# A change to a kernel

A Trainium2 kernel in Tile. Each change is traced through the code before it is run; then its result is given, and at the end why.

## The reference

~~~python
import numpy as np
import jax
import jax.numpy as jnp
def _softmax(x, axis=-1):
    return jax.nn.softmax(x, axis=axis)
def _gelu(x):
    return jax.nn.gelu(x, approximate=True)
def _silu(x):
    return jax.nn.silu(x)
def _sigmoid(x):
    return jax.nn.sigmoid(x)
def _layernorm(x, axis=-1, eps=1e-05):
    m = jnp.mean(x, axis=axis, keepdims=True)
    v = jnp.var(x, axis=axis, keepdims=True)
    return (x - m) / jnp.sqrt(v + eps)
def _scatter_add(tgt, idx, src, axis=0):
    return tgt.at[idx].add(src)
def _segment_sum(src, seg, n):
    return jax.ops.segment_sum(src, seg, n)
kernel_name = 'mk_adaln_d1_jaxref_r4_ba4b26'
def setup_inputs(seed: int=0):
    np.random.seed(seed)
    _w = jnp.asarray
    def _L0_attn_setup():
        import jax, jax.numpy as jnp
        import numpy as np
        NUM_HEADS = 16
        key = jax.random.key(seed)
        k1, k2, k3, k4 = jax.random.split(key, 4)
        B, N, D = (4, 512, 256)
        inputs = jax.random.normal(k1, (B, N, D), dtype=jnp.float32)
        w_in = jax.random.normal(k2, (3 * D, D), dtype=jnp.float32) * D ** (-0.5)
        w_out = jax.random.normal(k3, (D, D), dtype=jnp.float32) * D ** (-0.5)
        b_out = jax.random.normal(k4, (D,), dtype=jnp.float32) * 0.02
        return {'inputs': inputs, 'w_in': w_in, 'w_out': w_out, 'b_out': b_out}
    _L0_attn_in = _L0_attn_setup()
    def _L0_ffn_setup():
        import jax, jax.numpy as jnp
        import numpy as np
        DIM = 256
        def _reference_tuple_inner(x, W_r, W_k, W_v, mu_r, mu_k):
            B, T, C = x.shape
            x_prev = jnp.concatenate([jnp.zeros((B, 1, C), x.dtype), x[:, :-1, :]], axis=1)
            xr = mu_r * x + (1.0 - mu_r) * x_prev
            xk = mu_k * x + (1.0 - mu_k) * x_prev
            r = jax.nn.sigmoid(jnp.einsum('btc,dc->btd', xr, W_r))
            k = jnp.einsum('btc,dc->btd', xk, W_k)
            k_act = jnp.square(jax.nn.relu(k))
            out = r * jnp.einsum('btc,dc->btd', k_act, W_v)
            new_state = x[:, -1, :]
            return (out, new_state)
        key = jax.random.key(seed)
        ks = jax.random.split(key, 6)
        B, T, C = (8, 512, DIM)
        x = jax.random.normal(ks[0], (B, T, C), dtype=jnp.float32)
        s = 1.0 / np.sqrt(C)
        W_r = jax.random.uniform(ks[1], (C, C), jnp.float32, -s, s)
        W_k = jax.random.uniform(ks[2], (C, C), jnp.float32, -s, s)
        W_v = jax.random.uniform(ks[3], (C, C), jnp.float32, -s, s)
        mu_r = jax.random.uniform(ks[4], (C,), jnp.float32)
        mu_k = jax.random.uniform(ks[5], (C,), jnp.float32)
        return {'x': x, 'W_r': W_r, 'W_k': W_k, 'W_v': W_v, 'mu_r': mu_r, 'mu_k': mu_k}
    _L0_ffn_in = _L0_ffn_setup()
    _L0_c = _w((lambda *s: np.random.randn(*s).astype(np.float32) * 0.05)(8, 256))
    _L0_wmod = _w((lambda *s: np.random.randn(*s).astype(np.float32) * 0.05)(256, 6 * 256) * 256 ** (-0.5))
    _d = {'L0_attn_inputs': _L0_attn_in['inputs'], 'L0_attn_w_in': _L0_attn_in['w_in'], 'L0_attn_w_out': _L0_attn_in['w_out'], 'L0_attn_b_out': _L0_attn_in['b_out'], 'L0_ffn_W_r': _L0_ffn_in['W_r'], 'L0_ffn_W_k': _L0_ffn_in['W_k'], 'L0_ffn_W_v': _L0_ffn_in['W_v'], 'L0_ffn_mu_r': _L0_ffn_in['mu_r'], 'L0_ffn_mu_k': _L0_ffn_in['mu_k'], 'L0_c': _L0_c, 'L0_wmod': _L0_wmod}
    _x0 = _d['L0_attn_inputs']
    _d['L0_attn_inputs'] = jax.random.normal(jax.random.fold_in(jax.random.key(seed), 1), (8, 1024, 256), dtype=_x0.dtype)
    del _x0
    return _d
def reference(L0_attn_inputs, L0_attn_w_in, L0_attn_w_out, L0_attn_b_out, L0_ffn_W_r, L0_ffn_W_k, L0_ffn_W_v, L0_ffn_mu_r, L0_ffn_mu_k, L0_c, L0_wmod):
    def _L0_attn_ref(inputs, w_in, w_out, b_out):
        import jax, jax.numpy as jnp
        import numpy as np
        NUM_HEADS = 16
        B, N, D = inputs.shape
        H = NUM_HEADS
        Hd = D // H
        qkv = jnp.einsum('bnd,ed->bne', inputs, w_in)
        q, k, v = jnp.split(qkv, 3, axis=-1)
        q = q.reshape(B, N, H, Hd).transpose(0, 2, 1, 3)
        k = k.reshape(B, N, H, Hd).transpose(0, 2, 1, 3)
        v = v.reshape(B, N, H, Hd).transpose(0, 2, 1, 3)
        scores = jnp.einsum('bhqd,bhkd->bhqk', q, k) * Hd ** (-0.5)
        causal = jnp.triu(jnp.ones((N, N), dtype=bool), k=1)
        scores = jnp.where(causal, -jnp.inf, scores)
        attn = jax.nn.softmax(scores, axis=-1)
        out = jnp.einsum('bhqk,bhkd->bhqd', attn, v)
        out = out.transpose(0, 2, 1, 3).reshape(B, N, D)
        return jnp.einsum('bnd,ed->bne', out, w_out) + b_out
    def _L0_ffn_ref(x, W_r, W_k, W_v, mu_r, mu_k):
        import jax, jax.numpy as jnp
        import numpy as np
        DIM = 256
        def _reference_tuple_inner(x, W_r, W_k, W_v, mu_r, mu_k):
            B, T, C = x.shape
            x_prev = jnp.concatenate([jnp.zeros((B, 1, C), x.dtype), x[:, :-1, :]], axis=1)
            xr = mu_r * x + (1.0 - mu_r) * x_prev
            xk = mu_k * x + (1.0 - mu_k) * x_prev
            r = jax.nn.sigmoid(jnp.einsum('btc,dc->btd', xr, W_r))
            k = jnp.einsum('btc,dc->btd', xk, W_k)
            k_act = jnp.square(jax.nn.relu(k))
            out = r * jnp.einsum('btc,dc->btd', k_act, W_v)
            new_state = x[:, -1, :]
            return (out, new_state)
        return _reference_tuple_inner(x, W_r, W_k, W_v, mu_r, mu_k)[0]
    x = L0_attn_inputs
    mod = (_silu(L0_c) @ L0_wmod).reshape(L0_c.shape[0], 6, 1, -1)
    sa, ca, ga, sb, cb, gb = (mod[:, 0], mod[:, 1], mod[:, 2], mod[:, 3], mod[:, 4], mod[:, 5])
    ga = (2 * (ga >= 0) - 1) * jnp.maximum(jnp.abs(ga), 0.25)
    gb = (2 * (gb >= 0) - 1) * jnp.maximum(jnp.abs(gb), 0.25)
    h = _layernorm(x, axis=-1) * (1 + ca) + sa
    x = x + ga * _L0_attn_ref(h, L0_attn_w_in, L0_attn_w_out, L0_attn_b_out)
    h = _layernorm(x, axis=-1) * (1 + cb) + sb
    x = x + gb * _L0_ffn_ref(h, L0_ffn_W_r, L0_ffn_W_k, L0_ffn_W_v, L0_ffn_mu_r, L0_ffn_mu_k)
    return x
_drawn_inputs = setup_inputs
def setup_inputs(seed=0):
    import zlib
    import numpy as np
    out = dict(_drawn_inputs(seed))
    spreads = {}
    factors = {'L0_attn_b_out': 25.454,
     'L0_ffn_W_r': 8.0,
     'L0_ffn_W_k': 3.02,
     'L0_ffn_W_v': 2.769,
     'L0_ffn_mu_r': 8.0,
     'L0_ffn_mu_k': 5.006}
    for name, (base, spread) in spreads.items():
        noise = np.random.default_rng([zlib.crc32(name.encode()), seed]).standard_normal(out[name].shape)
        drawn = base * np.exp(spread * noise) if base else spread * noise
        out[name] = jnp.asarray(drawn.astype(out[name].dtype))
    for name, factor in factors.items():
        out[name] = (out[name] * factor).astype(out[name].dtype)
    return out
~~~

## The kernel

This version passes the check below. Lines that stand in the diff are not repeated here, as marked.

~~~python
from contextlib import ExitStack
# ... lines 2 to 8 stand in the diff
ALU = mybir.AluOpType
AX = mybir.AxisListType
PSUM = bass.MemoryType.PSUM
P = 128
B, N, D = 8, 1024, 256
H, HD = 16, 16
DC = D // P
CW = 512
NC = N // CW
NT = CW // P
# ... lines 19 to 39 stand in the diff
    tc: tile.TileContext,
    x: bass.AP,
    wqk: bass.AP,
    wv: bass.AP,
    wo: bass.AP,
    b_out: bass.AP,
    w_r: bass.AP,
    w_k: bass.AP,
    w_v: bass.AP,
    mu_r: bass.AP,
    mu_k: bass.AP,
    cT: bass.AP,
    wmod: bass.AP,
    out: bass.AP,
):
# ... lines 55 to 80 stand in the diff
        nc.sync.dma_start(
            wgate[:, :, n, :],
            wmod[:, k * D : (k + 1) * D].rearrange("(c p) e -> p c e", p=P),
        )
    wo_sb = load(wo, D, "wo_sb")
    wr_sb = load(w_r, D, "wr_sb")
    wk_sb = load(w_k, D, "wk_sb")
    wfv_sb = load(w_v, D, "wfv_sb")
    mus = const.tile([P, 2, DC], F32, tag="mus", name="mus")
    for n, mu in enumerate((mu_r, mu_k)):
        nc.sync.dma_start(mus[:, n, :], mu.rearrange("(c p) -> p c", p=P))
    b_bc = const.tile([P, D], F32, tag="b_bc", name="b_bc")
# ... lines 93 to 111 stand in the diff
        for f in range(DC):
            at = (n * DC + f) * B
            for c in range(DC):
                nc.tensor.matmul(
                    pm[:, at : at + B],
                    wm[:, c, f * P : (f + 1) * P],
                    scT[:, c, :],
                    start=(c == 0),
                    stop=(c == DC - 1),
                )
    nc.vector.tensor_copy(modT.rearrange("p k f b -> p (k f b)"), pm[:, : 4 * DC * B])
# ... lines 123 to 470 stand in the diff
    L0_attn_w_out,
    L0_attn_b_out,
    L0_ffn_W_r,
    L0_ffn_W_k,
    L0_ffn_W_v,
    L0_ffn_mu_r,
    L0_ffn_mu_k,
    L0_c,
    L0_wmod,
):
    import numpy as np
    import concourse.bacc as bacc
    from concourse.bass_utils import run_bass_kernel_spmd
    w_in = np.asarray(L0_attn_w_in)
    qk = np.zeros((2, H, ST, D), w_in.dtype)
    qk[:, :, :HD] = w_in[: 2 * D].reshape(2, H, HD, D)
    given = {
        "x": L0_attn_inputs,
        "wqk": qk.reshape(2 * H * ST, D).T,
        "wv": w_in[2 * D :].T,
        "wo": np.asarray(L0_attn_w_out).T,
        "b_out": L0_attn_b_out,
        "w_r": np.asarray(L0_ffn_W_r).T,
        "w_k": np.asarray(L0_ffn_W_k).T,
        "w_v": np.asarray(L0_ffn_W_v).T,
        "mu_r": L0_ffn_mu_r,
        "mu_k": L0_ffn_mu_k,
        "cT": np.asarray(L0_c).T,
        "wmod": L0_wmod,
    }
    nc = bacc.Bacc("TRN2", target_bir_lowering=False, num_devices=1)
    arrays, args = {}, []
    for name, a in given.items():
        a = np.ascontiguousarray(a)
        arrays[f"in_{name}"] = a
        args.append(
            nc.dram_tensor(
                f"in_{name}", a.shape, mybir.dt.from_np(a.dtype), kind="ExternalInput"
            ).ap()
        )
    args.append(nc.dram_tensor("out_0", (B, N, D), F32, kind="ExternalOutput").ap())
    with tile.TileContext(nc) as tc:
        adaln_block(tc, *args)
    r = run_bass_kernel_spmd(nc, [arrays], core_ids=[0])
    return r.results[0]["out_0"]
~~~

## The check

Each version is built for the chip and then run in the instruction-level simulator with its race detector on. The run must end, and the outputs must be finite and agree with the reference within bounds. A version can fail by a data race, a semaphore race, a deadlock, NaN or inf, wrong values, a read of memory that it has not written, or a refusal by the build. The simulator fills memory that was never written with NaN and refuses most reads of bytes that still belong to an earlier tile. Tile gives a tile its slot at its first write; tiles of one tag take their slots in the order in which the code first writes them, while other ready work may be reordered; a deadlock over slots is found when the kernel is built.

## Change 1, to the kernel above

~~~diff
--- before.py
+++ after.py
@@ -2,7 +2,7 @@
 import concourse.bass as bass
 import concourse.tile as tile
 from concourse import mybir
-from concourse.masks import make_causal_mask, make_identity
+from concourse.masks import make_identity
 from concourse._compat import with_exitstack
 F32 = mybir.dt.float32
 AF = mybir.ActivationFunctionType
@@ -19,21 +19,17 @@
 HG = 4
 NG = H // HG
 ST = 32
+AUG = HD + 1
 EPS = 1e-5
 SCALE = HD**-0.5
 MASKED = -1e30
-def merge(main, fill):
-    done = 0
-    for n, step in enumerate(main):
-        step()
-        upto = (n + 1) * len(fill) // len(main)
-        while done < upto:
-            fill[done]()
-            done += 1
-    for step in fill[done:]:
-        step()
-def part(steps, n, of):
-    return steps[n * len(steps) // of : (n + 1) * len(steps) // of]
+LOWEST = -3e38
+KEPT = 2 * NG
+STEPS = (
+    [(0, i, True) for i in range(NT)]
+    + [(1, i, False) for i in range(NT)]
+    + [(1, i, True) for i in range(NT)]
+)
 @with_exitstack
 def adaln_block(
     ctx: ExitStack,
@@ -55,26 +51,35 @@
     nc = tc.nc
     const = ctx.enter_context(tc.tile_pool(name="const", bufs=1))
     sb = ctx.enter_context(tc.tile_pool(name="sb", bufs=1))
-    psp = ctx.enter_context(tc.tile_pool(name="psp", bufs=3, space=PSUM))
-    pso = ctx.enter_context(tc.tile_pool(name="pso", bufs=2, space=PSUM))
-    def ps(name):
-        return psp.tile([P, 1024], F32, tag="ps", name=name)
-    stages = [(b, c) for b in range(B) for c in range(NC)]
-    S = [dict() for _ in stages]
-    def load_x(s):
-        b, c = stages[s]
-        S[s]["x"] = sb.tile([P, NT, D], F32, tag="x", bufs=4, name=f"x{s}")
-        nc.sync.dma_start(
-            S[s]["x"],
-            x[b, c * CW : (c + 1) * CW, :].rearrange("(t p) d -> p t d", p=P),
-        )
-    load_x(0)
+    ps_t = ctx.enter_context(tc.tile_pool(name="ps_t", bufs=2, space=PSUM))
+    ps_s = ctx.enter_context(tc.tile_pool(name="ps_s", bufs=1, space=PSUM))
+    ps_o = ctx.enter_context(tc.tile_pool(name="ps_o", bufs=1, space=PSUM))
+    ps_f = ctx.enter_context(tc.tile_pool(name="ps_f", bufs=1, space=PSUM))
+    def bank(name):
+        return ps_f.tile([P, CW], F32, tag="f", name=name)
+    A = {(b, c): {} for b in range(B) for c in range(NC)}
+    G = [dict() for _ in range(B)]
+    U = [dict() for _ in range(B * NG)]
+    def tokens(ap, b, c):
+        return ap[b, c * CW : (c + 1) * CW, :].rearrange("(t p) d -> p t d", p=P)
+    def load_xa(b, c):
+        A[b, c]["xa"] = sb.tile([P, NT, D], F32, tag="xa", name=f"xa{b}_{c}")
+        nc.sync.dma_start(A[b, c]["xa"], tokens(x, b, c))
+    load_xa(0, 0)
     def load(ap, cols, name):
         t = const.tile([P, DC, cols], F32, tag=name, name=name)
         nc.sync.dma_start(t, ap.rearrange("(c p) e -> p c e", p=P))
         return t
     scT = load(cT, B, "scT")
-    wqk_sb = load(wqk, 2 * NG * P, "wqk_sb")
+    wqk_sb = const.tile([P, DC, 2 * D], F32, tag="wqk_sb", name="wqk_sb")
+    for c in range(DC):
+        padded = sb.tile([P, 2 * H, ST], F32, tag="h", bufs=2, name=f"padded{c}")
+        nc.sync.dma_start(
+            padded, wqk[c * P : (c + 1) * P, :].rearrange("p (h e) -> p h e", e=ST)
+        )
+        nc.vector.tensor_copy(
+            wqk_sb[:, c, :].rearrange("p (h e) -> p h e", e=HD), padded[:, :, :HD]
+        )
     wv_sb = load(wv, D, "wv_sb")
     wgate = const.tile([P, DC, 2, D], F32, tag="wgate", name="wgate")
     for n, k in enumerate((2, 5)):
@@ -93,19 +98,41 @@
     nc.sync.dma_start(b_bc, b_out.partition_broadcast(P))
     ident = const.tile([P, P], F32, tag="ident", name="ident")
     make_identity(nc, ident)
-    mask = const.tile([P, P], F32, tag="mask", name="mask")
-    make_causal_mask(nc, mask, MASKED)
+    mask = const.tile([P, CW], F32, tag="mask", name="mask")
+    nc.gpsimd.memset(mask, 0.0)
+    nc.gpsimd.affine_select(
+        out=mask[:, CW - P :],
+        in_=mask[:, CW - P :],
+        pattern=[[-1, P]],
+        compare_op=ALU.is_ge,
+        fill=MASKED,
+        base=0,
+        channel_multiplier=1,
+    )
     m_half = const.tile([P, NT], F32, tag="m_half", name="m_half")
     nc.gpsimd.memset(m_half, -0.5)
-    imus = const.tile([P, 2, DC], F32, tag="imus", name="imus")
-    nc.vector.tensor_scalar(imus, mus, -1.0, 1.0, ALU.mult, ALU.add)
+    q_of, k_of = [], []
+    for u in range(KEPT):
+        q_of.append(const.tile([P, N], F32, tag=f"q{u}", name=f"q{u}"))
+        k_of.append(const.tile([P, N], F32, tag=f"k{u}", name=f"k{u}"))
+        (nc.vector if u % 2 else nc.gpsimd).memset(k_of[u], 1.0)
+    v_of = []
+    for n in range(2 * NC):
+        v_of.append(const.tile([P, NT, H, ST], F32, tag=f"v{n}", name=f"v{n}"))
+        (nc.vector if n % 2 else nc.gpsimd).memset(
+            v_of[n].rearrange("p t h e -> p (t h e)"), 1.0
+        )
+    def v_tile(b, i):
+        return v_of[(b * NC + i // NT) % (2 * NC)][:, i % NT]
     modT = const.tile([P, 4, DC, B], F32, tag="modT", name="modT")
     sg = const.tile([P, DC, B], F32, tag="sg", name="sg")
-    nc.scalar.activation(sg, scT, AF.Sigmoid)
+    nc.scalar.activation(sg, scT, AF.Exp, scale=-1.0)
+    nc.vector.tensor_scalar_add(sg, sg, 1.0)
+    nc.vector.reciprocal(sg, sg)
     nc.vector.tensor_mul(scT, scT, sg)
-    pm = ps("pm")
+    pm = bank("pm")
     for n, k in enumerate((0, 1, 3, 4)):
-        wm = sb.tile([P, DC, D], F32, tag="hT", name=f"wm{n}")
+        wm = sb.tile([P, DC, D], F32, tag="h", bufs=2, name=f"wm{n}")
         nc.sync.dma_start(
             wm, wmod[:, k * D : (k + 1) * D].rearrange("(c p) e -> p c e", p=P)
         )
@@ -123,348 +150,420 @@
     for n in (1, 3):
         nc.vector.tensor_scalar_add(modT[:, n], modT[:, n], 1.0)
     SHIFT_A, SCALE_A, SHIFT_B, SCALE_B = range(4)
-    G = [dict() for _ in range(B)]
     def gates(b):
-        scb = sb.tile([P, DC, P], F32, tag="scb", name=f"scb{b}")
+        scb = sb.tile([P, DC, P], F32, tag="sums", bufs=2, name=f"scb{b}")
         nc.gpsimd.tensor_copy(scb, scT[:, :, b : b + 1].to_broadcast([P, DC, P]))
-        pg = ps(f"pg{b}")
+        pg = bank(f"pg{b}")
         for c in range(DC):
             nc.tensor.matmul(
-                pg[:, : 2 * D],
+                pg,
                 scb[:, c, :],
                 wgate[:, c].rearrange("p n e -> p (n e)"),
                 start=(c == 0),
                 stop=(c == DC - 1),
             )
-        both = sb.tile([P, 2, 2 * D], F32, tag="ka", name=f"gates{b}")
+        both = sb.tile([P, 2, 2 * D], F32, tag="h", bufs=2, name=f"gates{b}")
         sign, gate = both[:, 0, :], both[:, 1, :]
-        nc.vector.tensor_scalar(sign, pg[:, : 2 * D], 0.0, 2.0, ALU.is_ge, ALU.mult)
-        nc.scalar.activation(gate, pg[:, : 2 * D], AF.Abs)
+        nc.vector.tensor_scalar(sign, pg, 0.0, 2.0, ALU.is_ge, ALU.mult)
+        nc.scalar.activation(gate, pg, AF.Abs)
         nc.gpsimd.tensor_scalar_max(gate, gate, 0.25)
         nc.vector.scalar_tensor_tensor(gate, sign, -1.0, gate, ALU.add, ALU.mult)
-        G[b]["wo"] = sb.tile([P, DC, D], F32, tag="wob", name=f"wob{b}")
-        G[b]["wv"] = sb.tile([P, DC, D], F32, tag="wvb", name=f"wvb{b}")
-        G[b]["bias"] = sb.tile([P, D], F32, tag="biasb", name=f"biasb{b}")
+        G[b]["wo"] = sb.tile([P, DC, D], F32, tag="wob", bufs=2, name=f"wob{b}")
+        G[b]["wv"] = sb.tile([P, DC, D], F32, tag="wvb", bufs=2, name=f"wvb{b}")
+        G[b]["bias"] = sb.tile([P, D], F32, tag="biasb", bufs=2, name=f"biasb{b}")
         for n, (to, of) in enumerate(((G[b]["wo"], wo_sb), (G[b]["wv"], wfv_sb))):
             for c in range(DC):
                 nc.gpsimd.tensor_mul(
                     to[:, c, :], of[:, c, :], gate[:, n * D : (n + 1) * D]
                 )
         nc.gpsimd.tensor_mul(G[b]["bias"], b_bc, gate[:, :D])
-    def layernorm(s, tag):
-        xt = S[s]["x"]
-        st = sb.tile([P, NT, 6], F32, tag="st", bufs=2, name=f"st{tag}{s}")
-        mv = sb.tile([P, NT, 2], F32, tag="mv", bufs=2, name=f"mv{tag}{s}")
-        rs = sb.tile([P, NT], F32, tag="rs", bufs=2, name=f"rs{tag}{s}")
+    def statistics(xt, S, tag):
+        st = sb.tile([P, NT, 6], F32, tag="st", bufs=2, name=f"st{tag}")
+        mv = sb.tile([P, NT, 2], F32, tag="mv", bufs=2, name=f"mv{tag}")
+        rs = sb.tile([P, NT], F32, tag="rs", bufs=2, name=f"rs{tag}")
         for t in range(NT):
             nc.vector.bn_stats(st[:, t, :], xt[:, t, :])
             nc.vector.bn_aggr(mv[:, t, :], st[:, t, :])
         nc.vector.tensor_scalar_add(rs, mv[:, :, 1], EPS)
         nc.gpsimd.tensor_tensor(rs, rs, m_half, ALU.pow)
-        h = sb.tile([P, NT, D], F32, tag="h", name=f"h{tag}{s}")
+        S["mv"], S["rs"] = mv, rs
+    def normalise(xt, S, tag):
+        h = sb.tile([P, NT, D], F32, tag="h", bufs=2, name=f"h{tag}")
         for t in range(NT):
             nc.vector.tensor_scalar(
                 h[:, t, :],
                 xt[:, t, :],
-                mv[:, t, 0:1],
-                rs[:, t : t + 1],
+                S["mv"][:, t, 0:1],
+                S["rs"][:, t : t + 1],
                 ALU.subtract,
                 ALU.mult,
             )
         return h
-    def transposed(h, to, b, shift, scale, name):
-        pt = ps(name)
-        for c in range(DC):
-            for t in range(NT):
-                nc.tensor.transpose(
-                    pt[:, c * CW + t * P : c * CW + (t + 1) * P],
-                    h[:, t, c * P : (c + 1) * P],
-                    ident,
-                )
-        for c in range(DC):
-            nc.scalar.activation(
-                to[c],
-                pt[:, c * CW : (c + 1) * CW],
-                AF.Identity,
-                bias=modT[:, shift, c, b : b + 1],
-                scale=modT[:, scale, c, b : b + 1],
+    def transposed(h, to, b, d, shift, scale, name):
+        pt = bank(name)
+        for t in range(NT):
+            nc.tensor.transpose(
+                pt[:, t * P : (t + 1) * P], h[:, t, d * P : (d + 1) * P], ident
             )
-    def prep(s):
-        b, c = stages[s]
-        A = S[s]
+        nc.scalar.activation(
+            to,
+            pt,
+            AF.Identity,
+            bias=modT[:, shift, d, b : b + 1],
+            scale=modT[:, scale, d, b : b + 1],
+        )
+    def rows(to, lhs, rhs, ts):
+        for n, t in enumerate(ts):
+            for d in range(DC):
+                nc.tensor.matmul(
+                    to[:, n * D : (n + 1) * D],
+                    lhs[:, d, t * P : (t + 1) * P],
+                    rhs[:, d, :],
+                    start=(d == 0),
+                    stop=(d == DC - 1),
+                )
+    def prep(b, c):
+        S = A[b, c]
+        def stats():
+            statistics(S["xa"], S, f"a{b}_{c}")
         def norm():
-            A["h"] = layernorm(s, "a")
-        def turn():
-            A["hT"] = sb.tile([P, DC, CW], F32, tag="hT", name=f"hT{s}")
-            to = [A["hT"][:, d, :] for d in range(DC)]
-            transposed(A["h"], to, b, SHIFT_A, SCALE_A, f"pta{s}")
-        def qk(g):
-            pq = ps(f"pq{s}_{g}")
-            for n in range(2):
-                at = (n * NG + g) * P
-                for d in range(DC):
-                    nc.tensor.matmul(
-                        pq[:, n * CW : (n + 1) * CW],
-                        wqk_sb[:, d, at : at + P],
-                        A["hT"][:, d, :],
-                        start=(d == 0),
-                        stop=(d == DC - 1),
+            S["h"] = normalise(S["xa"], S, f"a{b}_{c}")
+            nxt = b * NC + c + 1
+            if nxt < B * NC:
+                load_xa(nxt // NC, nxt % NC)
+        def turn(d):
+            if d == 0:
+                S["hT"] = sb.tile([P, DC, CW], F32, tag="hT", name=f"hT{b}_{c}")
+            transposed(S["h"], S["hT"][:, d, :], b, d, SHIFT_A, SCALE_A, f"pta{b}_{c}_{d}")
+        def qk(n, half):
+            pq = bank(f"pq{b}_{c}_{n}_{half}")
+            at = n * D + half * P
+            for d in range(DC):
+                nc.tensor.matmul(
+                    pq,
+                    wqk_sb[:, d, at : at + P],
+                    S["hT"][:, d, :],
+                    start=(d == 0),
+                    stop=(d == DC - 1),
+                )
+            w = sb.tile([P, CW], F32, tag="qk", bufs=2, name=f"qk{b}_{c}_{n}_{half}")
+            if n == 0:
+                nc.scalar.mul(w, pq, SCALE)
+            else:
+                nc.scalar.copy(w, pq)
+            for g2 in range(2):
+                to = (q_of, k_of)[n][(b * NG + 2 * half + g2) % KEPT]
+                for j in range(HG):
+                    nc.sync.dma_start(
+                        to[j * ST : j * ST + HD, c * CW : (c + 1) * CW],
+                        w[(g2 * HG + j) * HD : (g2 * HG + j + 1) * HD, :],
                     )
-            q = sb.tile([P, CW], F32, tag="q", bufs=2 * NG, name=f"q{s}_{g}")
-            k = sb.tile([P, CW], F32, tag="k", bufs=3 * NG, name=f"k{s}_{g}")
-            nc.scalar.mul(q, pq[:, :CW], SCALE)
-            nc.scalar.copy(k, pq[:, CW:])
-            A["q", g], A["k", g] = q, k
-        def v():
-            pv = ps(f"pv{s}")
-            for t in range(NT):
-                for d in range(DC):
-                    nc.tensor.matmul(
-                        pv[:, t * D : (t + 1) * D],
-                        A["hT"][:, d, t * P : (t + 1) * P],
-                        wv_sb[:, d, :],
-                        start=(d == 0),
-                        stop=(d == DC - 1),
-                    )
-            va = sb.tile([P, NT * H, ST], F32, tag="v", bufs=3, name=f"v{s}")
-            nc.gpsimd.memset(va[:, :, HD:], 1.0)
-            nc.vector.tensor_copy(
-                va[:, :, :HD], pv.rearrange("p (a e) -> p a e", e=HD)
+        def v(t0):
+            pv = bank(f"pv{b}_{c}_{t0}")
+            rows(pv, S["hT"], wv_sb, (t0, t0 + 1))
+            to = v_of[(b * NC + c) % (2 * NC)]
+            nc.scalar.copy(
+                to[:, t0 : t0 + 2, :, :HD],
+                pv.rearrange("p (t h e) -> p t h e", t=2, e=HD),
             )
-            A["v"] = va.rearrange("p (t h) e -> p t h e", h=H)
-        return [norm, turn, *[lambda g=g: qk(g) for g in range(NG)], v]
-    def scores(s, g, t):
-        b, c = stages[s]
-        A = S[s]
-        n = (c * NT + t + 1) * P
-        U = A["p", g, t] = {}
-        def products(to, j):
-            rows = slice(j * ST, j * ST + HD)
-            for kc in range(c + 1):
-                upto = min(CW, n - kc * CW)
+        return [
+            stats,
+            norm,
+            lambda: turn(0),
+            lambda: turn(1),
+            *[lambda n=n, half=half: qk(n, half) for half in range(2) for n in range(2)],
+            lambda: v(0),
+            lambda: v(2),
+        ]
+    def maxima(u, k, half):
+        c, i, diagonal = STEPS[k]
+        V = U[u]
+        q, kk = q_of[u % KEPT], k_of[u % KEPT]
+        t = NT - 1 - i if diagonal else i
+        n = (t + 1) * P if diagonal else CW
+        k0 = c * CW if diagonal else 0
+        q0 = c * CW + t * P
+        if ("max", c) not in V:
+            V["max", c] = sb.tile([P, HG * NT], F32, tag="max", bufs=3, name=f"max{u}_{c}")
+        mx = V["max", c]
+        js = (2 * half, 2 * half + 1)
+        pp = ps_s.tile([P, 2, CW], F32, tag="s", name=f"pp{u}_{k}_{half}")
+        def products():
+            for n2, j in enumerate(js):
+                rs = slice(j * ST, j * ST + HD)
                 nc.tensor.matmul(
-                    to[:, kc * CW : kc * CW + upto],
-                    A["q", g][rows, t * P : (t + 1) * P],
-                    S[s - c + kc]["k", g][rows, :upto],
+                    pp[:, n2, :n],
+                    q[rs, q0 : q0 + P],
+                    kk[rs, k0 : k0 + n],
                     start=True,
                     stop=True,
                 )
-        def exponentials(of, j):
-            w = sb.tile([P, NC * CW], F32, tag="p", bufs=9, name=f"p{s}_{g}_{t}_{j}")
-            nc.scalar.activation(w[:, :n], of[:, :n], AF.Exp, bias=U["max"][:, j : j + 1])
-            U[j] = w
-        def two_heads(j0):
-            pp = ps(f"pp{s}_{g}_{t}_{j0}").rearrange("p (j k) -> p j k", k=CW)
-            for j in range(2):
-                products(pp[:, j, :], j0 + j)
-            diag = pp[:, :, n - P : n]
-            nc.vector.tensor_add(
-                diag, diag, mask.unsqueeze(1).to_broadcast([P, 2, P])
+        def largest():
+            if not diagonal:
+                nc.vector.tensor_reduce(
+                    mx.rearrange("p (j t) -> p j t", t=NT)[:, js[0] : js[0] + 2, t],
+                    pp,
+                    AX.X,
+                    ALU.max,
+                )
+                return
+            for n2, j in enumerate(js):
+                to = mx[:, j * NT + t : j * NT + t + 1]
+                nc.vector.tensor_tensor_reduce(
+                    out=pp[:, n2, :n],
+                    in0=pp[:, n2, :n],
+                    in1=mask[:, CW - n :],
+                    scale=1.0,
+                    scalar=to if c else LOWEST,
+                    op0=ALU.add,
+                    op1=ALU.max,
+                    accum_out=to,
+                )
+        return products, largest
+    def subtract(u, c):
+        V = U[u]
+        pt = bank(f"pmx{u}_{c}")
+        nc.tensor.transpose(pt[: HG * NT, :P], V["max", c], ident)
+        row = sb.tile([HG * NT, P], F32, tag="mrow", bufs=2, name=f"mrow{u}_{c}")
+        nc.scalar.mul(row, pt[: HG * NT, :P], -1.0)
+        for j in range(HG):
+            nc.sync.dma_start(
+                q_of[u % KEPT][
+                    j * ST + HD : j * ST + AUG, c * CW : (c + 1) * CW
+                ].rearrange("o (t q) -> o t q", q=P),
+                row[j * NT : (j + 1) * NT, :],
             )
-            nc.vector.tensor_reduce(
-                U["max"][:, j0 : j0 + 2], pp[:, :, :n], AX.X, ALU.max, negate=True
+    def weights(u, k, half):
+        c, i, diagonal = STEPS[k]
+        V = U[u]
+        q, kk = q_of[u % KEPT], k_of[u % KEPT]
+        lo = i * P if diagonal else 0
+        k0 = (c * NT + i) * P if diagonal else i * P
+        js = (2 * half, 2 * half + 1)
+        pw = ps_t.tile([P, 2, CW], F32, tag="t", name=f"pw{u}_{k}_{half}")
+        def products():
+            for n2, j in enumerate(js):
+                rs = slice(j * ST, j * ST + AUG)
+                nc.tensor.matmul(
+                    pw[:, n2, lo:],
+                    kk[rs, k0 : k0 + P],
+                    q[rs, c * CW + lo : (c + 1) * CW],
+                    start=True,
+                    stop=True,
+                )
+        def exponentials():
+            w = sb.tile([P, 2, CW], F32, tag="w", bufs=5, name=f"w{u}_{k}_{half}")
+            nc.scalar.activation(w[:, :, lo:], pw[:, :, lo:], AF.Exp)
+            if diagonal:
+                nc.gpsimd.affine_select(
+                    out=w[:, :, lo : lo + P],
+                    in_=w[:, :, lo : lo + P],
+                    pattern=[[0, 2], [1, P]],
+                    compare_op=ALU.is_ge,
+                    fill=0.0,
+                    base=0,
+                    channel_multiplier=-1,
+                )
+            V["w", k, half] = w
+        return products, exponentials
+    def attend(u, k):
+        c, i, diagonal = STEPS[k]
+        V = U[u]
+        b, g = divmod(u, NG)
+        lo = i * P if diagonal else 0
+        kt = c * NT + i if diagonal else i
+        first, last = kt == 0, kt == (c + 1) * NT - 1
+        if first:
+            V["po", c] = ps_o.tile([P, CW], F32, tag="o", name=f"po{u}_{c}")
+        for half in range(2):
+            w = V.pop(("w", k, half))
+            for n2 in range(2):
+                j = 2 * half + n2
+                nc.tensor.matmul(
+                    V["po", c][j * ST : (j + 1) * ST, lo:],
+                    v_tile(b, kt)[:, g * HG + j, :],
+                    w[:, n2, lo:],
+                    start=first,
+                    stop=last,
+                )
+        if last:
+            V["o", c] = sb.tile([P, CW], F32, tag="o", name=f"o{u}_{c}")
+            nc.scalar.copy(V["o", c], V["po", c])
+    def divide(u, c):
+        V = U[u]
+        b, g = divmod(u, NG)
+        sums = sb.tile([P, CW], F32, tag="sums", bufs=2, name=f"sums{u}_{c}")
+        nc.vector.stream_shuffle(
+            sums, V["o", c], [HD + n % HD for n in range(ST)]
+        )
+        nc.vector.reciprocal(sums, sums)
+        nc.gpsimd.tensor_mul(sums, V["o", c], sums)
+        if g == 0:
+            A[b, c]["oT"] = sb.tile([P, DC, CW], F32, tag=f"oT{c}", name=f"oT{b}_{c}")
+        for j in range(HG):
+            at = (g % 2) * HG * HD + j * HD
+            nc.sync.dma_start(
+                A[b, c]["oT"][at : at + HD, g // 2, :], sums[j * ST : j * ST + HD, :]
             )
-            for j in range(2):
-                exponentials(pp[:, j, :], j0 + j)
-        def one_head(j):
-            pp = ps(f"pp{s}_{g}_{t}_{j}")
-            products(pp, j)
-            diag = pp[:, n - P : n]
-            nc.vector.tensor_add(diag, diag, mask)
-            nc.vector.tensor_reduce(
-                U["max"][:, j : j + 1], pp[:, :n], AX.X, ALU.max, negate=True
-            )
-            exponentials(pp, j)
-        def first():
-            U["max"] = sb.tile([P, HG], F32, tag="max", bufs=3, name=f"max{s}_{g}_{t}")
-        if n <= CW:
-            return [first, *[lambda j=j: two_heads(j) for j in range(0, HG, 2)]]
-        return [first, *[lambda j=j: one_head(j) for j in range(HG)]]
-    def attend(s, g, t):
-        b, c = stages[s]
-        A = S[s]
-        U = A["p", g, t]
-        last_i = c * NT + t
-        pairs = [range(i, min(i + 2, last_i + 1)) for i in range(0, last_i + 1, 2)]
-        def turn(n):
-            blocks = pairs[n]
-            pt = ps(f"pt{s}_{g}_{t}_{n}")
-            for m, i in enumerate(blocks):
-                for j in range(HG):
-                    at = (m * HG + j) * P
-                    nc.tensor.transpose(
-                        pt[:, at : at + P], U[j][:, i * P : (i + 1) * P], ident
-                    )
-            w = sb.tile([P, 2 * HG * P], F32, tag="w", bufs=3, name=f"w{s}_{g}_{t}_{n}")
-            upto = len(blocks) * HG * P
-            if n % 3 == 1:
-                nc.vector.tensor_copy(w[:, :upto], pt[:, :upto])
-            else:
-                nc.scalar.copy(w[:, :upto], pt[:, :upto])
-            U["w", n] = w
-        def values(n):
-            w = U.pop(("w", n))
-            for m, i in enumerate(pairs[n]):
-                for j in range(HG):
-                    at = (m * HG + j) * P
-                    nc.tensor.matmul(
-                        A["po", g][j * ST : (j + 1) * ST, t * P : (t + 1) * P],
-                        S[s - c + i // NT]["v"][:, i % NT, g * HG + j, :],
-                        w[:, at : at + P],
-                        start=(i == 0),
-                        stop=(i == last_i),
-                    )
-        def step(n):
-            if n == 0 and t == 0:
-                A["po", g] = pso.tile([P, CW], F32, tag="o", name=f"po{s}_{g}")
-            if n < len(pairs):
-                turn(n)
-            if n > 0:
-                values(n - 1)
-            if n == len(pairs) and t == NT - 1:
-                o = sb.tile([P, CW], F32, tag="o", bufs=6, name=f"o{s}_{g}")
-                nc.scalar.copy(o, A["po", g])
-                A["o", g] = o
-        return [lambda n=n: step(n) for n in range(len(pairs) + 1)]
-    def post(s):
-        b, c = stages[s]
-        A = S[s]
-        def divide(t0):
-            pt = ps(f"pd{s}_{t0}")
-            for t in range(2):
-                for g in range(NG):
-                    at = (t * NG + g) * P
-                    nc.tensor.transpose(
-                        pt[:, at : at + P],
-                        A["o", g][:, (t0 + t) * P : (t0 + t + 1) * P],
-                        ident,
-                    )
-            if t0 == 0:
-                A["on"] = sb.tile([P, NT, D], F32, tag="mix0", name=f"on{s}")
-            heads = pt.rearrange("p (a e) -> p a e", e=ST)
-            rc = sb.tile([P, 2 * H], F32, tag="rc", bufs=2, name=f"rc{s}_{t0}")
-            nc.vector.reciprocal(rc, heads[:, :, HD])
-            nc.vector.tensor_mul(
-                A["on"][:, t0 : t0 + 2, :].rearrange("p t (h e) -> p (t h) e", e=HD),
-                heads[:, :, :HD],
-                rc.unsqueeze(2).to_broadcast([P, 2 * H, HD]),
-            )
-        def project():
-            pt = ps(f"po{s}")
+    def post(b, c):
+        S = A[b, c]
+        before = {}
+        def load_xb():
+            S["x"] = sb.tile([P, NT, D], F32, tag="xb", bufs=2, name=f"xb{b}_{c}")
+            nc.sync.dma_start(S["x"], tokens(x, b, c))
+        def bias():
+            for t in range(NT):
+                nc.gpsimd.tensor_add(S["x"][:, t, :], S["x"][:, t, :], G[b]["bias"])
+        def flat(t0):
+            return S["x"][:, t0 : t0 + 2, :].rearrange("p t e -> p (t e)")
+        def project(t0):
+            py = bank(f"py{b}_{c}_{t0}")
+            rows(py, S["oT"], G[b]["wo"], (t0, t0 + 1))
+            nc.vector.tensor_add(flat(t0), flat(t0), py)
+        def stats():
+            statistics(S["x"], S, f"b{b}_{c}")
+        def norm():
+            S["h2"] = normalise(S["x"], S, f"b{b}_{c}")
+        def turn(d):
+            if d == 0:
+                S["h2T"] = sb.tile([P, DC, CW + 1], F32, tag="h2T", name=f"h2T{b}_{c}")
+                if c == 0:
+                    nc.gpsimd.memset(S["h2T"][:, :, 0:1], 0.0)
+                else:
+                    nc.gpsimd.tensor_copy(S["h2T"][:, :, 0:1], A[b, 0]["edge"])
+            to = S["h2T"][:, d, 1:]
+            transposed(S["h2"], to, b, d, SHIFT_B, SCALE_B, f"ptb{b}_{c}_{d}")
+        def mix():
+            if c == 0:
+                S["edge"] = sb.tile([P, DC, 1], F32, tag="edge", name=f"edge{b}")
+                nc.gpsimd.tensor_copy(S["edge"], S["h2T"][:, :, CW:])
+            S["step"] = sb.tile([P, DC, CW], F32, tag="step", name=f"step{b}_{c}")
+            S["mix"] = sb.tile([P, DC, CW], F32, tag="mix", name=f"mix{b}_{c}")
             for d in range(DC):
-                for t in range(NT):
-                    nc.tensor.transpose(
-                        pt[:, d * CW + t * P : d * CW + (t + 1) * P],
-                        A["on"][:, t, d * P : (d + 1) * P],
-                        ident,
-                    )
-            oT = sb.tile([P, DC, CW], F32, tag="mix1", name=f"oT{s}")
-            nc.scalar.copy(oT.rearrange("p d q -> p (d q)"), pt)
-            for t in range(NT):
-                nc.gpsimd.tensor_add(A["x"][:, t, :], A["x"][:, t, :], G[b]["bias"])
-            py = ps(f"py{s}")
-            rows(py, oT, G[b]["wo"])
-            xf = A["x"].rearrange("p t e -> p (t e)")
-            nc.vector.tensor_add(xf, xf, py)
-        def rows(to, lhs, rhs):
-            for t in range(NT):
-                for d in range(DC):
-                    nc.tensor.matmul(
-                        to[:, t * D : (t + 1) * D],
-                        lhs[:, d, t * P : (t + 1) * P],
-                        rhs[:, d, :],
-                        start=(d == 0),
-                        stop=(d == DC - 1),
-                    )
-        def norm():
-            A["h2"] = layernorm(s, "b")
-        def turn():
-            hT = sb.tile([P, DC, CW + 1], F32, tag="h2T", bufs=2, name=f"h2T{s}")
-            to = [hT[:, d, 1:] for d in range(DC)]
-            transposed(A["h2"], to, b, SHIFT_B, SCALE_B, f"ptb{s}")
-            if c == 0:
-                nc.gpsimd.memset(hT[:, :, 0:1], 0.0)
-            else:
-                nc.gpsimd.tensor_copy(hT[:, :, 0:1], S[s - 1]["h2T"][:, :, CW:])
-            A["h2T"] = hT
-        def mix(n):
-            to = sb.tile([P, DC, CW], F32, tag=f"mix{n}", name=f"mix{n}_{s}")
+                nc.gpsimd.tensor_sub(
+                    S["step"][:, d, :], S["h2T"][:, d, 1:], S["h2T"][:, d, :CW]
+                )
+        def mixed(n):
             for d in range(DC):
-                nc.vector.tensor_scalar_mul(
-                    to[:, d, :], A["h2T"][:, d, :CW], imus[:, n, d : d + 1]
-                )
                 nc.vector.scalar_tensor_tensor(
-                    to[:, d, :],
-                    A["h2T"][:, d, 1:],
+                    (S["mix"], S["step"])[n][:, d, :],
+                    S["step"][:, d, :],
                     mus[:, n, d : d + 1],
-                    to[:, d, :],
+                    S["h2T"][:, d, :CW],
                     ALU.mult,
                     ALU.add,
                 )
-            A["mix", n] = to
-        def receptance():
-            pr = ps(f"pr{s}")
-            rows(pr, A["mix", 0], wr_sb)
-            A["r"] = sb.tile([P, NT * D], F32, tag="r", name=f"r{s}")
-            nc.scalar.activation(A["r"], pr, AF.Sigmoid)
-        def key():
-            pk = ps(f"pk{s}")
-            for e in range(DC):
-                for d in range(DC):
-                    nc.tensor.matmul(
-                        pk[:, e * CW : (e + 1) * CW],
-                        wk_sb[:, d, e * P : (e + 1) * P],
-                        A["mix", 1][:, d, :],
-                        start=(d == 0),
-                        stop=(d == DC - 1),
-                    )
-            ka = sb.tile([P, DC, CW], F32, tag="ka", name=f"ka{s}")
-            nc.scalar.activation(ka.rearrange("p d q -> p (d q)"), pk, AF.Relu)
+        def receptance(t0):
+            pr = bank(f"pr{b}_{c}_{t0}")
+            rows(pr, S["mix"], wr_sb, (t0, t0 + 1))
+            r = sb.tile([P, CW], F32, tag="r", bufs=2, name=f"r{b}_{c}_{t0}")
+            nc.scalar.activation(r, pr, AF.Exp, scale=-1.0)
+            S["r", t0] = r
+        def sigmoid(t0):
+            r = S["r", t0]
+            nc.vector.tensor_scalar_add(r, r, 1.0)
+            nc.vector.reciprocal(r, r)
+        def key(e):
+            pk = bank(f"pk{b}_{c}_{e}")
             for d in range(DC):
-                nc.gpsimd.tensor_mul(ka[:, d, :], ka[:, d, :], ka[:, d, :])
-            A["ka"] = ka
-        def value():
-            pv = ps(f"pkv{s}")
-            rows(pv, A["ka"], G[b]["wv"])
-            nc.vector.tensor_mul(A["r"], A["r"], pv)
-            xf = A["x"].rearrange("p t e -> p (t e)")
-            nc.gpsimd.tensor_add(xf, xf, A["r"])
-            nc.sync.dma_start(
-                out[b, c * CW : (c + 1) * CW, :].rearrange("(t p) d -> p t d", p=P),
-                A["x"],
-            )
+                nc.tensor.matmul(
+                    pk,
+                    wk_sb[:, d, e * P : (e + 1) * P],
+                    S["step"][:, d, :],
+                    start=(d == 0),
+                    stop=(d == DC - 1),
+                )
+            if e == 0:
+                S["ka"] = sb.tile([P, DC, CW], F32, tag="mix", name=f"ka{b}_{c}")
+            ka = S["ka"][:, e, :]
+            nc.scalar.activation(ka, pk, AF.Relu)
+            nc.gpsimd.tensor_mul(ka, ka, ka)
+        def value(t0):
+            pv = bank(f"pkv{b}_{c}_{t0}")
+            rows(pv, S["ka"], G[b]["wv"], (t0, t0 + 1))
+            r = S["r", t0]
+            nc.vector.tensor_mul(r, r, pv)
+            nc.gpsimd.tensor_add(flat(t0), flat(t0), r)
+            if t0:
+                nc.sync.dma_start(tokens(out, b, c), S["x"])
+        def both(*fs):
+            def f():
+                for g in fs:
+                    g()
+            return f
         return [
+            load_xb,
             *([lambda: gates(b)] if c == 0 else []),
-            lambda: divide(0),
-            lambda: divide(2),
-            project,
+            bias,
+            lambda: project(0),
+            lambda: project(2),
+            stats,
             norm,
-            turn,
-            lambda: mix(0),
-            lambda: mix(1),
-            receptance,
-            key,
-            value,
+            lambda: turn(0),
+            lambda: turn(1),
+            mix,
+            lambda: mixed(0),
+            both(lambda: receptance(0), lambda: mixed(1)),
+            both(lambda: receptance(2), lambda: sigmoid(0)),
+            both(lambda: key(0), lambda: sigmoid(2)),
+            lambda: key(1),
+            lambda: value(0),
+            lambda: value(2),
         ]
-    last = len(stages) - 1
-    units = [(g, t) for g in range(NG) for t in range(NT)]
-    for step in [*prep(0), *scores(0, *units[0])]:
-        step()
-    load_x(1)
-    for s in range(len(stages)):
-        if s + 2 <= last:
-            load_x(s + 2)
-        before = prep(s + 1) if s < last else []
-        after = post(s - 1) if s else []
-        for n, unit in enumerate(units):
-            fill = part(after, n, len(units))
-            if n + 1 < len(units):
-                fill += part(before, n, len(units) - 1) + scores(s, *units[n + 1])
-            elif s < last:
-                fill += scores(s + 1, *units[0])
-            merge(attend(s, *unit), fill)
-    for step in post(last):
-        step()
+    soon = []
+    def step(uT, uS, k, now, fill):
+        for half in range(2):
+            pT = weights(uT, k, half) if uT is not None else None
+            pS = maxima(uS, k, 1 - half) if uS is not None else None
+            for p in (pT, pS):
+                if p:
+                    p[0]()
+            for p in (pT, pS):
+                if p:
+                    p[1]()
+            if half == 0 and uT is not None:
+                done = (uT, k - 1) if k else (uT - 1, len(STEPS) - 1)
+                if done[0] >= 0:
+                    attend(*done)
+                    c, i, diagonal = STEPS[done[1]]
+                    if diagonal and i == NT - 1:
+                        soon.append((now + 1, lambda: divide(done[0], c)))
+        if uS is not None and k in (NT - 1, len(STEPS) - 1):
+            soon.append((now + 1, lambda: subtract(uS, 0 if k == NT - 1 else 1)))
+        while soon and soon[0][0] <= now:
+            soon.pop(0)[1]()
+        for f in fill:
+            f()
+    def spread(lists):
+        at = [(((n + 0.5) / len(a)), m, f) for m, a in enumerate(lists) for n, f in enumerate(a)]
+        return [f for *_, f in sorted(at, key=lambda z: z[:2])]
+    n_units = B * NG
+    now = 0
+    for f in prep(0, 0) + prep(0, 1):
+        f()
+    for k in range(len(STEPS)):
+        step(None, 0, k, now, [])
+        now += 1
+    late = []
+    for b in range(B):
+        before = prep(b + 1, 0) + prep(b + 1, 1) if b + 1 < B else []
+        after = post(b - 1, 0) + post(b - 1, 1) if b else []
+        n_fill = NG * len(STEPS)
+        n_before = n_fill - len(STEPS) - 1
+        slots = [[] for _ in range(n_fill)]
+        for n, f in enumerate(before):
+            slots[n * n_before // len(before)].append(f)
+        for n, f in enumerate(after):
+            slots[2 + n * (n_fill - 2) // len(after)].append(f)
+        for g in range(NG):
+            u = b * NG + g
+            for k in range(len(STEPS)):
+                step(u, u + 1 if u + 1 < n_units else None, k, now, slots[g * len(STEPS) + k])
+                now += 1
+    attend(n_units - 1, len(STEPS) - 1)
+    divide(n_units - 1, 1)
+    for f in post(B - 1, 0) + post(B - 1, 1):
+        f()
 def kernel(
     L0_attn_inputs,
     L0_attn_w_in,
~~~

### Trace

1. Hunks in order.
 - Imports: `make_causal_mask` goes. Constants: `AUG` 17, `LOWEST`, `KEPT` 8 and `STEPS` (12 entries) arrive.
 - Pools: `ps_t` (2 slots of 2 banks), `ps_s` (1 of 2), `ps_o` and `ps_f` (1 of 1).
 - `wqk_sb` is packed to `[P, DC, 512]` through `padded`.
 - `mask` is `[P, CW]`. Constant tiles `q0..7`, `k0..7`, `v0..3` arrive. Both sigmoids become Exp, add 1, reciprocal.
 - Helpers: `gates`, `statistics`, `normalise`, `transposed` and `rows` work one bank at a time.
 - `prep` scatters q and k by DMA. `maxima`, `subtract`, `weights`, `attend` and `divide` replace `scores` and the old `attend`.
 - `post` uses tags `xb`, `h2T`, `step`, `mix`, `r`, `oT0/1`. A new `step` loop has `soon` and 48 fill slots per batch.

2. PSUM: 2*2 + 2 + 1 + 1 = 8 banks. It fits exactly. Every `bank()` tile is `[P, 512]` fp32, one bank.

3. SBUF, bytes per partition, padded to 32.
 - Constants: scT 64, wqk 4096, wv 2048, wgate 4096, four weights 8192, mus 32, b_bc 1024, ident 512, mask 2048, m_half 32, q and k 65536, v 32768, modT 256, sg 64. Sum 120768.
 - `sb`: xa 4096, h 8192, sums 4096, wob 4096, wvb 4096, biasb 2048, st 192, mv 64, rs 64, hT 4096, qk 4096, max 192, mrow 1024, w 20480, o 2048, oT 8192, xb 8192, h2T 4128, edge 32, step 4096, mix 4096, r 4096. Sum 91712.
 - Total 212480 against about 208 KiB (about 212,800). It fits by about 300 bytes.

4. Packing of q and k. `padded[:, :, :HD]` gives 32 heads of 16 columns. `at = n * D + half * P` takes eight heads, and `w[(g2*HG+j)*HD : ...]` goes to rows j*32 to j*32+15 of unit tile `2*half+g2`. Is row 16 defined? k has it from `memset(k_of[u], 1.0)`, which the DMAs leave alone. For q it comes from `subtract`. Chunk 0's row is issued at k=4 of the maxima pass, a whole unit before `weights`. Chunk 1's is issued at the end of step 0, and `weights` first reads chunk 1 at k=4. Rows 17 to 31 of q are not read. This closes.

5. Reuse of q and k tiles. `prep(b+1)` writes the other four of eight. Its 20 steps land in slots `n*35//20`, the last at 33, and maxima for the next batch begin at slot 36. `v_of` indices alternate by batch as well, and the last `attend` of batch b-1 is issued in slot 0 before any fill. Ordered.

6. Maxima. In chunk 0 the initial value is `LOWEST`. In chunk 1 the four full-width steps write `mx[j, t]`, and then the diagonal ones use `scalar=to`. `mask[:, CW-n:]` puts the triangle on the last 128 columns, with keep when partition minus column >= 0. The operands are one PSUM input and one SBUF input, which the Trainium skill's PSUM page allows for VectorE. The transpose yields row j*4+t, and the DMA places four rows of 128 in one row of 512. Element counts agree at 512; whether the differing rank is accepted is not shown.

7. Weights. The full product k·q plus 1·(-max) is exponentiated before masking. Could a masked score overflow? Attention scores have a spread near 1 (q and k of unit scale, times 1/4), so differences stay far below 88. `affine_select` then keeps query >= key in the 128-column block. Correct.

8. `attend`: kt=0 covers all 512 columns with `start`, and later diagonal blocks cover `lo:`. Each j writes its own quadrant, so one head's start does not clear another's bits. Columns before 384 never get `stop`, and the skill's PSUM page says the last flag has no observable effect on hardware. `divide` shuffles rows 16..31 (sums from the ones in v) over each quadrant. The DMA target `(g % 2)*64 + j*16`, chunk `g//2`, equals the feature index.

9. Slot order of `oT1`, one slot. Batch b's first write comes in `divide` at step 13, but batch b-1's reads are `project` at n=19 and 20 of 33, slots 28 and 29. Is that a cycle? The DMAs of units 0 and 1 then hold both `sums` slots, and unit 2's `divide` (step 29) waits. `project(0)` and `project(2)` need `oT`, `xb`, `wob` and a bank, none of which comes from a held `sums`. `gates` took its `scb` at slot 3. So the reads are ready work and can go ahead. For `oT0` the write at step 5 waits for slots 6 and 7 in the same way. No cycle, only a stall.

10. Other single-slot tags. `mix`: `receptance(2)` is issued before `key(0)` first writes `ka`. `step`: `mixed(1)` overwrites it after `mixed(0)`, and `key` reads it before the next `mix`. `h2T`: chunk 0's last column is saved in `edge`. `w`: three live at most of five. `h`: two live at slot 3, of two. All close.

11. The sigmoids. `activation(sg, scT, AF.Exp, scale=-1.0)` acts on values near 0.05, which is harmless. `activation(r, pr, AF.Exp, scale=-1.0)` acts on the receptance product; how large is `pr`? `W_r` is uniform within 1/16, times 8: ±0.5, variance 0.083. `mu_r` is uniform over 0 to 8, so mu² averages 21.3 and (1-mu)² 14.3. With normalised h the input variance is about 35.6. Over 256 channels the variance of `pr` is 256*0.083*35.6, about 760, a spread near 27.6.

12. fp32 Exp overflows above about 88.7, which is 3.2 spreads. Of 8*1024*256 = 2.1 million elements, some 0.07 percent lie on that side, over a thousand. For these `r` becomes inf. Then inf + 1 = inf, the reciprocal is 0, and 0 times a finite `pv` is 0, so the output would still be right. The old `AF.Sigmoid` made no such value. The inf is certain on every schedule and stands in `r` on the way.

13. Weighing. Space, slot order, masking and layouts close. What stands is the inf written by `receptance`, first met in post(0, 0). The output absorbs it, so failure depends on the check counting an inf on the way. The forecast is that it is caught there. A pass is the near alternative, with the small SBUF margin and the `oT1` stall as lesser risks.

Verdict before the run: it produces NaN or inf (chance of passing: 42 in 100).

### Result

The version produced NaN or inf.

~~~text
NonfiniteError: dt.float32@pr0_0_0_2734_set:[[512, 128], [1, 512]]_acted has 287 nonfinite elements, 0.43792724609375%
~~~

## Trying a fix

Steps 11 and 12 found it. The message names `pr0_0_0`, post(0, 0)'s first receptance product, and 287 of its 128*512 activated values (0.4379 percent) are nonfinite. A repair that keeps Exp must bound the argument before `AF.Exp`; a clamp after it would come too late.

~~~diff
--- before.py
+++ after.py
@@ -458,5 +458,6 @@
             rows(pr, S["mix"], wr_sb, (t0, t0 + 1))
             r = sb.tile([P, CW], F32, tag="r", bufs=2, name=f"r{b}_{c}_{t0}")
-            nc.scalar.activation(r, pr, AF.Exp, scale=-1.0)
+            nc.vector.tensor_scalar_max(r, pr, -60.0)
+            nc.scalar.activation(r, r, AF.Exp, scale=-1.0)
             S["r", t0] = r
         def sigmoid(t0):
~~~

With `pr` held at -60 or above, the exponential is at most about 1.1e26, so adding 1 and taking the reciprocal stay finite. A clamped gate is about 1e-26 instead of something smaller, far below any output bound. The clamp writes the existing tile `r`, so slots and the small SBUF margin stay as they were. The run had already built and reached `pr0_0_0`; the remaining risk is wrong values or a race in later batches. Chance of passing: 84 in 100.

The patched version passed the check.

The run confirms that bounding the argument ends the nonfinite values and that the outputs agree; the patched version was not run on a chip. It removes the intermediate inf that the check rejects and keeps Exp, add 1 and reciprocal. It gives up ScalarE's direct read of `pr`: VectorE now evacuates that bank in one more instruction. The same unbounded form stays in `nc.scalar.activation(sg, scT, AF.Exp, scale=-1.0)`, harmless for these inputs near 0.05, but to be bounded if they grow.

## Why change 1 failed

Rule, from fp32 arithmetic in the code: a finite argument above about 88.7 gives exp an infinite result. Before the change `AF.Sigmoid` protected `receptance`, since it made no exponential as a stored value.

On a chip, inf + 1 = inf, its reciprocal is 0 and 0 times a finite `pv` is 0, which is the right limit, so by arithmetic only the checker objects. The Trainium skill's ScalarE page gives +Inf for exp of +Inf. That a finite argument past the range also gives inf is taken here from fp32 arithmetic and the simulator's message; the chip was not run.

The trace in hindsight. Steps 11 and 12 decided it, with the right cause. Step 12's estimate of 0.07 percent would give about 46 elements per tile, so the normal-tail estimate is low for the tile that failed.

Step 4 is false in "a whole unit before `weights`": chunk 0's row is issued at k=4 and read at the next unit's k=0, 8 steps later of the unit's 12. The order still holds.

Step 13 guessed that the check counts an inf on the way; the first run settles it. The patched version keeps the slot order, the DMA shapes of step 6 and the small SBUF margin, so those doubts close for build and simulator.

To carry over. When a sigmoid is rewritten as Exp, add 1 and reciprocal, bound its argument from the scaled inputs: below about -88.7 the intermediate is inf, and this check rejects it even though the final product would be finite.
